# A change to a kernel

A Trainium2 kernel in raw Bass. Each change is traced through the code before it is run; then its result is given, and at the end why.

## The inputs

From the reference program:

~~~python
kernel_name = 'mk_xattn_ffn_d1_seqx_r8_068f8f'
~~~

The reference program's inputs, by name, type and shape:

~~~text
x: float32 [8, 128, 512]
ctx_4096: float32 [8, 128, 512]
L0_xattn_Wq: float32 [512, 4096]
L0_xattn_Wk: float32 [512, 512]
L0_xattn_Wv: float32 [512, 512]
L0_xattn_Wo: float32 [4096, 512]
L0_ffn_w_gate: float32 [1376, 512]
L0_ffn_w_up: float32 [1376, 512]
L0_ffn_w_down: float32 [512, 1376]
~~~

## The kernel

This version passes the check below. Parts that the changes do not touch are left out, as marked.

~~~python
from contextlib import ExitStack
import concourse.bass as bass
from concourse import mybir
F32 = mybir.dt.float32
F16 = mybir.dt.float16
I32 = mybir.dt.int32
ALU = mybir.AluOpType
ACT = mybir.ActivationFunctionType
AX = mybir.AxisListType
P = 128
B, T, H = 8, 128, 512
TOK = B * T
HC = H // P
NG, GH, D = 4, 8, 128
FF = 1376
FT = -(-FF // P)
BLK = 32
QUADS = 16
UNITS = 3 * FT
X_SCALE = 2.0 ** 6
W_SCALE = 2.0 ** 10
QKV_SCALE = 2.0 ** 6
P_SCALE = 2.0 ** 12
PROJ_OUT = QKV_SCALE / (X_SCALE * W_SCALE)
HEAD_OUT = QKV_SCALE / (P_SCALE * QKV_SCALE)
WO_OUT = 1.0 / (QKV_SCALE * W_SCALE)
SCORE = float(D) ** -0.5 / QKV_SCALE ** 2
QMAX = 65535.0
ROUND1 = 1.5 * 2.0 ** 23
SIG_STEPS = 65536.0
WMAX = 7.0
KB = 256
AHEAD = 2
Q_AHEAD = 6
STEPS = NG * QUADS
LATE = STEPS - Q_AHEAD
P_ACT = range(5, 10)
OQ_AT = (0, 5, FT)
X2_AT = {60: (0, 1), 61: (2, 3), 62: (4, 5), 63: (6,)}
EARLY = 4
SLOT_OF = (5, 9, 13, 25)
WO_AT = (1, 2, 3, 4, 5, 6, 13, 14)
WQ_AT = (7, 8, 8, 9, 10, 10, 11, 11)
def units_at(t, stage):
    n = t - stage
    return (EARLY + n // 2,) if n >= 0 and n % 2 == 0 and EARLY + n // 2 < UNITS else ()
def units_in(slot, stage):
    return tuple(v for v, s in enumerate(SLOT_OF) if s + stage == slot)
def wo_at(t):
    g, k = t // QUADS, t % QUADS
    return tuple((g + 1) * GH + j for j in range(GH) if WO_AT[j] == k and g < NG - 1)
def wq_at(t):
    g, k = t // QUADS, t % QUADS
    return tuple((g + 1) * GH + j for j in range(GH) if WQ_AT[j] == k and g < NG - 1)
def build(nc, x, ctx_t, wq, wk, wv, wo, w_units, w_ready, out):
    stack = ExitStack()
    with stack:
        arena = stack.enter_context(nc.sbuf_tensor("arena", [P, 204 * KB], F32))
        def f32(kb, n):
            return arena[:, kb * KB:kb * KB + n]
        def f16(kb, n):
            return arena[:, kb * KB:kb * KB + n // 2].bitcast(F16)
        def small(name, shape, dt=F32):
            return stack.enter_context(nc.sbuf_tensor(name, shape, dt))
        def sem(name):
            return stack.enter_context(nc.semaphore(name))
# ... lines 67 to 90 left out
        up = f32(60, FT * TOK).rearrange("p (t n) -> p t n", t=FT)
        gate = f32(104, FT * TOK).rearrange("p (t n) -> p t n", t=FT)
        oq = f16(104, 2 * FT * TOK).rearrange("p (r t n) -> p r t n", r=2, t=FT)
        wd_s = f16(148, FT * 1024).rearrange("p (u r n) -> p u r n", u=FT, r=2)
        sig = f32(170, 4096).rearrange("p (s n) -> p s n", s=4)
        x2t_i, up_i, gate_i, sig_i = (a.bitcast(I32) for a in (x2t, up, gate, sig))
        ident = small("ident", [P, P])
        warm = small("warm", [P, 512], F16)
# ... lines 99 to 107 left out
        amax = small("amax", [P, 2, 16])
        wscale = small("wscale", [P, 2, 16])
        winv = small("winv", [P, 2, 16])
        stats = small("stats", [P, 5, 2, 2 * FT])
        top = small("top", [P, 4])
        top_i = top[:, :].bitcast(I32)
        y_ext = small("y_ext", [P, B, 2])
        worst = small("worst", [P, 2, 2])
        worst_all = small("worst_all", [P, 2, 2])
        qc = small("qc", [P, 5, 12])
        QX, QG, QU, QP, QO = range(5)
        psum = stack.enter_context(nc.psum_tensor("bank", [P, 8, 512], F32))
        banks = [psum[:, i, :] for i in range(8)]
        SC, OB, YB, QB, WB = 0, 4, 5, 6, 7
# ... lines 122 to 126 left out
        f_loaded, w_stored = sem("f_loaded"), [sem("w_stored0"), sem("w_stored1")]
        wg_loaded, wu_loaded, wd_loaded = sem("wg_loaded"), sem("wu_loaded"), sem("wd_loaded")
        stored = sem("stored")
        ident_set, mhalf_set, warm_set = sem("ident_set"), sem("mhalf_set"), sem("warm_set")
        src_hi, src_lo = sem("src_hi"), sem("src_lo")
        wk_hi, wk_lo, wv_hi, wv_lo = sem("wk_hi"), sem("wk_lo"), sem("wv_hi"), sem("wv_lo")
        kv_mm, kv_hi, kv_free = sem("kv_mm"), sem("kv_hi"), sem("kv_free")
# ... lines 134 to 145 left out
        ln2_stat, ln2_mv, ln2_var, ln2_rstd, ln2_out = (sem(n) for n in ("ln2_stat", "ln2_mv", "ln2_var", "ln2_rstd", "ln2_out"))
        x2_mm, x2_copied, y_ext_out, x2_stat = sem("x2_mm"), sem("x2_copied"), sem("y_ext_out"), sem("x2_stat")
        o_stat = sem("o_stat")
        worst_out, worst_red, q_inv, q_set, dve_chain = (sem(n) for n in ("worst_out", "worst_red", "q_inv", "q_set", "dve_chain"))
        xq_round, xq_clip, xq_hi, xq_lo = (sem(n) for n in ("xq_round", "xq_clip", "xq_hi", "xq_lo"))
        g_mm, g_free, u_mm, u_free = sem("g_mm"), sem("g_free"), sem("u_mm"), sem("u_free")
        g_round, g_clip, sig_out, sig_round, sig_left, sig_clip, gs_out = (
# ... lines 153 to 156 left out
        oq_round, oq_clip, oq_hi, oq_lo = (sem(n) for n in ("oq_round", "oq_clip", "oq_hi", "oq_lo"))
# ... lines 158 to 175 left out
            def load_wq(n):
                if n >= 2:
                    sp.wait_ge(wq_lo, n - 1)
                sp.dma_start(wq_raw[:, n % 2], wq_d[:, :, n * D:(n + 1) * D]).then_inc(wq_loaded[n % 2], 16)
            def load_wo(n):
                if n >= 2:
                    sp.wait_ge(wo_lo, n - 1)
                sp.dma_start(wo_raw[:, n % 2], wo[n * D:(n + 1) * D, :]).then_inc(wo_loaded[n % 2], 16)
            def load_unit(v):
                if v >= 1:
                    sp.wait_ge(w_norm, v)
                sp.dma_start(f_raw, units_d[:, v, :]).then_inc(f_loaded, 16)
            def store_unit(v):
                sp.wait_ge(w_lo, v + 1)
                sp.dma_start(ready_d[:, v, :], f_out[:, v % 2].rearrange("p r n -> p (r n)")).then_inc(w_stored[v % 2], 16)
            def turn_p(t):
                sp.wait_ge(p_lo, t + 1)
                sp.dma_start_transpose(pt_s[:, t % 2].rearrange("p r c (h t) -> p (r c h) t", h=4),
                                       p_16[:, t % 2].rearrange("p r n -> p (r n)")).then_inc(pt_loaded[t % 2], 16)
            def load_turned(dst, u, loaded):
                sp.dma_start_transpose(dst.rearrange("p r (c n) -> p (r c) n", n=P), w_ready[u]).then_inc(loaded, 16)
# ... lines 197 to 246 left out
        def _(pe):
            def three(bank, a, b, chunks, start=True, stop=True):
                last = None
                for c in range(chunks):
                    for n, (i, j) in enumerate(((0, 0), (0, 1), (1, 0))):
                        last = nc.tensor.matmul(bank, a(i, c), b(j, c), start=start and c == 0 and n == 0,
                                                stop=stop and c == chunks - 1 and n == 2)
                return last
            def k_tile(slot, n, half, g):
                pe.wait_ge(kv_free, n)
                three(banks[g][:, :], lambda r, c: wkv_s[:, 0, r, c, g * D:(g + 1) * D],
                      lambda r, c: src_t[:, slot, r, c, half * 512:(half + 1) * 512], HC).then_inc(kv_mm, 1)
            def v_tile(slot, n, tile, j):
                pe.wait_ge(kv_free, n)
                three(banks[j][:, :], lambda r, c: src_t[:, slot, r, c, tile * P:(tile + 1) * P],
                      lambda r, c: wkv_s[:, 1, r, c, :], HC).then_inc(kv_mm, 1)
            def transpose_x(b):
                pe.wait_ge(ln_out, b + 1)
                pe.wait_ge(xt_free, b + 1)
                for c in range(HC):
                    mm = nc.tensor.transpose(banks[4 + b % 4][:, c * P:(c + 1) * P], xln[:, b, c * P:(c + 1) * P], ident[:, :])
                mm.then_inc(xt_mm, 1)
            def keep_warm(n):
                for _ in range(n):
                    nc.tensor.matmul(banks[OB][:, :], warm[:, 0:P], warm[:, :], start=True, stop=True)
# ... lines 272 to 298 left out
            def q_head(f, i):
                h, pair = 2 * (f % 4) + i, f % QUADS // 4
                return three(banks[QB + f % 2][:, i * 256:i * 256 + 256],
                             lambda r, c: wq_s[:, r, c, h * D:(h + 1) * D],
                             lambda r, c: src_t[:, 5, r, c, pair * 256:(pair + 1) * 256], HC)
            def q_first(f):
                if f % QUADS < 4:
                    pe.wait_ge(wq_lo, f // QUADS * GH + 2 * (f % QUADS) + 2)
                if f >= 2:
                    pe.wait_ge(q_lo, f - 1)
                q_head(f, 0)
            def q_second(f):
                q_head(f, 1).then_inc(q_mm, 1)
# ... lines 312 to 326 left out
            def head_out(t):
                g, b = t // QUADS, t % QUADS // 2
                pe.wait_ge(pt_loaded[t % 2], 16 * (t // 2 + 1))
                for c in range(2):
                    for n, (i, r) in enumerate(((0, 0), (0, 1), (1, 0))):
                        mm = nc.tensor.matmul(banks[OB][:, :], kv[:, g + 1, 2 + i, (c * B + b) * P:(c * B + b + 1) * P],
                                              pt_s[:, t % 2, r, c, :], start=c == 0 and n == 0, stop=c == 1 and n == 2)
                mm.then_inc(pv_mm, 1)
            def project(t):
                par, hq = t // QUADS % 2, t % 2
                if t % QUADS == 0:
                    pe.wait_ge(wo_lo, t // QUADS * GH + GH)
                if hq == 0 and t >= 2:
                    pe.wait_ge(y_add, t // 2)
                pe.wait_ge(o_hi, t + 1)
                for hh in range(4):
                    for r in range(2):
                        nc.tensor.matmul(banks[YB][:, :], o_s[:, 0, hh * P:(hh + 1) * P], wo_s[:, par, r, hq * 4 + hh, :],
                                         start=hq == 0 and hh == 0 and r == 0, stop=False)
                pe.wait_ge(o_lo, t + 1)
                for hh in range(4):
                    mm = nc.tensor.matmul(banks[YB][:, :], o_s[:, 1, hh * P:(hh + 1) * P], wo_s[:, par, 0, hq * 4 + hh, :],
                                          start=False, stop=hq == 1 and hh == 3)
                mm.then_inc(wo_mm, 1)
            def transpose_x2(b):
                pe.wait_ge(ln2_out, b + 1)
                if b >= 2:
                    pe.wait_ge(x2_copied, b - 1)
                for c in range(HC):
                    mm = nc.tensor.transpose(banks[QB + b % 2][:, c * P:(c + 1) * P], xln2[:, b, c * P:(c + 1) * P], ident[:, :])
                mm.then_inc(x2_mm, 1)
# ... lines 358 to 388 left out
            project(STEPS - 1)
            keep_warm(12)
            transpose_x2(B - 1)
            keep_warm(14)
            def ffn_part(m, th, t, c):
                for n, (i, j) in enumerate(((0, 0), (0, 1), (1, 0))):
                    mm = nc.tensor.matmul(banks[t % 4][:, :], wgu[:, m * FT + t, i, c * P:(c + 1) * P],
                                          xq[:, j, c, th * 512:(th + 1) * 512],
                                          start=c == 0 and n == 0, stop=c == HC - 1 and n == 2)
                return mm
            def ffn_tiles(m, th, first, mm_sem, free_sem):
                for t in range(first, FT):
                    pe.wait_ge(free_sem, th * FT + t + 1)
                    for c in range(HC):
                        mm = ffn_part(m, th, t, c)
                    mm.then_inc(mm_sem, 1)
# ... lines 405 to 422 left out
            for t in range(4):
                pe.wait_ge(g_free, 2 * FT + min(t, 2) + 1)
                for c in range(HC):
                    mm = ffn_part(1, 0, t, c)
                mm.then_inc(u_mm, 1)
            ffn_tiles(1, 0, 4, u_mm, u_free)
            ffn_tiles(1, 1, 0, u_mm, u_free)
            pe.wait_ge(worst_out, 4)
            keep_warm(16)
            pe.wait_ge(wd_loaded, 16 * FT)
            pe.wait_ge(u_free, 2 * FT + 3)
            for b in range(B):
                if b >= 4:
                    pe.wait_ge(y_ready, b - 3)
                for t in range(FT):
                    if t in OQ_AT:
                        pe.wait_ge(oq_lo, 2 * b + OQ_AT.index(t) + 1)
                    for m, (h, r) in enumerate(((0, 0), (0, 1), (1, 0))):
                        mm = nc.tensor.matmul(banks[b % 4][:, :], oq[:, h, t, b * P:(b + 1) * P], wd_s[:, t, r, :],
                                              start=t == 0 and m == 0, stop=t == FT - 1 and m == 2)
                mm.then_inc(d_mm, 1)
        @block.scalar
        def _(act):
            def hi(dst, src, scale):
                return nc.scalar.activation(dst, src, ACT.Copy, scale=scale)
            def wq_upper(n):
                act.wait_ge(wq_loaded[n % 2], 16 * (n // 2 + 1))
                hi(wq_s[:, 0, :, n % GH * D:(n % GH + 1) * D], wq_raw[:, n % 2], W_SCALE).then_inc(wq_hi, 1)
            def wo_upper(n):
                act.wait_ge(wo_loaded[n % 2], 16 * (n // 2 + 1))
                hi(wo_s[:, n // GH % 2, 0, n % GH, :], wo_raw[:, n % 2], W_SCALE).then_inc(wo_hi, 1)
            def unit_hi(v):
                act.wait_ge(w_dq, v + 1)
                if v >= 2:
                    act.wait_ge(w_stored[v % 2], 16 * (v // 2))
                hi(f_out[:, v % 2, 0], f_w[:, v % 2], W_SCALE).then_inc(w_hi, 1)
            def k_hi(n, src, half, g, bank):
                act.wait_ge(kv_mm, n)
                at = half * 512 + src * TOK
                hi(kv[:, 1 + g, 0, at:at + 512], banks[bank][:, :], PROJ_OUT).then_inc(kv_hi, 1)
            def v_hi(n, col, bank):
                act.wait_ge(kv_mm, n)
                hi(kv[:, 1:5, 2, col:col + P], banks[bank][:, :].rearrange("p (g d) -> p g d", g=NG), PROJ_OUT).then_inc(kv_hi, 1)
            def xt_upper(b):
                act.wait_ge(xt_mm, b + 1)
                hi(src_t[:, 5, 0, :, b * P:(b + 1) * P], banks[4 + b % 4][:, :].rearrange("p (c t) -> p c t", c=HC),
                   X_SCALE).then_inc(xt_hi, 1)
            def q_upper(f):
                act.wait_ge(q_mm, f + 1)
                head = 2 * (f % 4)
                hi(q_s[:, f // 4 % 2, 0, head:head + 2, :], banks[QB + f % 2][:, :].rearrange("p (h t) -> p h t", h=2),
                   PROJ_OUT).then_inc(q_hi, 1)
            def exps(t):
                if t >= 2:
                    act.wait_ge(p_lo, t - 1)
                act.wait_ge(max_out, t + 1)
                for hh in range(4):
                    bank = banks[SC + 2 * (t % 2) + hh // 2]
                    nc.scalar.activation(p_s[:, t % 2, :, hh, :],
                                         bank[:, (hh % 2) * 256:(hh % 2) * 256 + 256].rearrange("p (c t) -> p c t", c=2), ACT.Exp,
                                         bias=nmax[:, hh:hh + 1], scale=SCORE,
                                         accum_out=psums[:, t % 2, hh:hh + 1]).then_inc(exp_out, 1)
            def p_upper(t):
                act.wait_ge(norm_out, t + 1)
                hi(p_16[:, t % 2, 0, :], p_s[:, t % 2].rearrange("p c h t -> p (c h t)"), 1.0).then_inc(p_hi, 1)
            def copy_x2(b):
                act.wait_ge(x2_mm, b + 1)
                nc.scalar.activation(x2t[:, :, b * P:(b + 1) * P], banks[QB + b % 2][:, :].rearrange("p (c t) -> p c t", c=HC),
                                     ACT.Copy, scale=1.0).then_inc(x2_copied, 1)
# ... lines 492 to 548 left out
            def rounded(dst, src, q):
                return nc.scalar.activation(dst, src, ACT.Copy, scale=qc[:, q, 6:7])
            def xq_half(i):
                act.wait_ge(xq_clip, i + 1)
                hi(xq[:, 0, i % HC, (i // HC) * 512:(i // HC) * 512 + 512], x2t[:, i % HC, (i // HC) * 512:(i // HC) * 512 + 512],
                   0.5).then_inc(xq_hi, 1)
# ... lines 555 to 562 left out
            act.wait_ge(q_inv, 2)
            rounded(top_i[:, 0:1], worst_all[:, 0, 0:1], QG).then_inc(top_round, 1)
            for t in range(FT + 1):
                if t < FT:
                    rounded(gate_i[:, t, :], gate[:, t, :], QG).then_inc(g_round, 1)
                if t == 0:
                    act.wait_ge(top_clip, 1)
                    nc.scalar.activation(top[:, 1:2], top[:, 0:1], ACT.Sigmoid, scale=qc[:, QG, 3:4]).then_inc(top_step, 1)
                    act.wait_ge(top_step, 1)
                    nc.scalar.activation(top_i[:, 2:3], top[:, 1:2], ACT.Copy, scale=SIG_STEPS).then_inc(top_step, 1)
                    act.wait_ge(top_step, 2)
                    nc.scalar.activation(top[:, 3:4], top_i[:, 2:3], ACT.Relu, bias=QMAX, scale=-1.0).then_inc(top_step, 1)
                if t >= 1:
                    s, z = (t - 1) % 4, t - 1
                    act.wait_ge(g_clip, z + 1)
                    if z >= 4:
                        act.wait_ge(gs_out, z - 3)
                    nc.scalar.activation(sig[:, s, :], gate[:, z, :], ACT.Sigmoid, scale=qc[:, QG, 3:4]).then_inc(sig_out, 1)
                    act.wait_ge(sig_out, z + 1)
                    nc.scalar.activation(sig_i[:, s, :], sig[:, s, :], ACT.Copy, scale=SIG_STEPS).then_inc(sig_round, 1)
                    act.wait_ge(sig_round, z + 1)
                    nc.scalar.activation(sig[:, s, :], sig_i[:, s, :], ACT.Relu, bias=QMAX, scale=-1.0).then_inc(sig_left, 1)
            act.wait_ge(q_inv, 3)
            for t in range(FT):
                rounded(up_i[:, t, :], up[:, t, :], QU).then_inc(u_round, 1)
                rounded(gate_i[:, t, :], gate[:, t, :], QP).then_inc(p_round, 1)
                if t in P_ACT:
                    n = P_ACT.index(t)
                    act.wait_ge(p_round, t + 1)
                    if n == 0:
                        act.wait_ge(q_set, 3)
                    nc.scalar.activation(gate[:, t, :], gate_i[:, t, :], ACT.Relu, bias=qc[:, QP, 5:6], scale=1.0).then_inc(p_above, 1)
                    act.wait_ge(p_above, n + 1)
                    nc.scalar.activation(gate[:, t, :], gate[:, t, :], ACT.Relu, bias=QMAX, scale=-1.0).then_inc(p_left, 1)
            def oq_half(i):
                b, tiles = i // 2, slice(OQ_AT[i % 2], OQ_AT[i % 2 + 1])
                act.wait_ge(oq_clip, i + 1)
                hi(oq[:, 0, tiles, b * P:(b + 1) * P], up[:, tiles, b * P:(b + 1) * P], 0.5).then_inc(oq_hi, 1)
            act.wait_ge(q_inv, 4)
            for i in range(2 * B):
                b, tiles = i // 2, slice(OQ_AT[i % 2], OQ_AT[i % 2 + 1])
                rounded(up_i[:, tiles, b * P:(b + 1) * P], up[:, tiles, b * P:(b + 1) * P], QO).then_inc(oq_round, 1)
                if i >= 1:
                    oq_half(i - 1)
            oq_half(2 * B - 1)
        @block.vector
        def _(dve):
            def lo(dst, src, part, scale):
                return nc.vector.scalar_tensor_tensor(out=dst, in0=src, scalar=scale, in1=part, op0=ALU.mult, op1=ALU.subtract)
            chained = [0]
            def chain(instruction):
                chained[0] += 1
                instruction.then_inc(dve_chain, 1)
                dve.wait_ge(dve_chain, chained[0])
            dve.sem_inc(kv_free, 4)
            dve.sem_inc(xt_free, 4)
            dve.sem_inc(g_free, 3)
            nc.vector.memset(mhalf[:, :], -0.5).then_inc(mhalf_set, 1)
            def k_lo(n, src, half, g, bank):
                dve.wait_ge(kv_hi, n)
                at = half * 512 + src * TOK
                lo(kv[:, 1 + g, 1, at:at + 512], banks[bank][:, :], kv[:, 1 + g, 0, at:at + 512], PROJ_OUT).then_inc(kv_free, 1)
            def v_lo(n, col, bank):
                dve.wait_ge(kv_hi, n)
                lo(kv[:, 1:5, 3, col:col + P], banks[bank][:, :].rearrange("p (g d) -> p g d", g=NG),
                   kv[:, 1:5, 2, col:col + P], PROJ_OUT).then_inc(kv_free, 1)
            def xt_lower(b):
                dve.wait_ge(xt_hi, b + 1)
                cols = slice(b * P, (b + 1) * P)
                lo(src_t[:, 5, 1, :, cols], banks[4 + b % 4][:, :].rearrange("p (c t) -> p c t", c=HC), src_t[:, 5, 0, :, cols],
                   X_SCALE).then_inc(xt_free, 1)
            def wq_lower(n):
                dve.wait_ge(wq_hi, n + 1)
                at = slice(n % GH * D, (n % GH + 1) * D)
                lo(wq_s[:, 1, :, at], wq_raw[:, n % 2], wq_s[:, 0, :, at], W_SCALE).then_inc(wq_lo, 1)
            def wo_lower(n):
                dve.wait_ge(wo_hi, n + 1)
                par, j = n // GH % 2, n % GH
                lo(wo_s[:, par, 1, j, :], wo_raw[:, n % 2], wo_s[:, par, 0, j, :], W_SCALE).then_inc(wo_lo, 1)
            def q_lower(f):
                dve.wait_ge(q_hi, f + 1)
                buf, head = f // 4 % 2, 2 * (f % 4)
                lo(q_s[:, buf, 1, head:head + 2, :], banks[QB + f % 2][:, :].rearrange("p (h t) -> p h t", h=2),
                   q_s[:, buf, 0, head:head + 2, :], PROJ_OUT).then_inc(q_lo, 1)
            def maxima(t):
                dve.wait_ge(sc_mm, t + 1)
                s = SC + 2 * (t % 2)
                nc.vector.tensor_reduce(nraw[:, :], psum[:, s:s + 2, :].rearrange("p b (h t) -> p (b h) t", h=2),
                                        AX.X, ALU.max, negate=True).then_inc(nraw_out, 1)
                dve.wait_ge(nraw_out, t + 1)
                nc.vector.tensor_scalar(nmax[:, :], nraw[:, :], SCORE, None, ALU.mult).then_inc(max_out, 1)
            def p_lower(t):
                dve.wait_ge(p_hi, t + 1)
                lo(p_16[:, t % 2, 1, :], p_s[:, t % 2].rearrange("p c h t -> p (c h t)"), p_16[:, t % 2, 0, :], 1.0).then_inc(p_lo, 1)
            def reciprocals(t):
                dve.wait_ge(exp_out, 4 * t + 4)
                nc.vector.reciprocal(rsum[:, t % 2, :], psums[:, t % 2, :]).then_inc(rsum_out, 1)
# ... lines 660 to 670 left out
            def unit_round(v):
                w = f_w[:, v % 2, :]
                dve.wait_ge(w_norm, v + 1)
                nc.vector.tensor_scalar(w, w, ROUND1, ROUND1 - WMAX - 1, ALU.add, ALU.max).then_inc(w_clip, 1)
                dve.wait_ge(w_clip, v + 1)
                nc.vector.tensor_scalar(w, w, ROUND1 + WMAX, ROUND1, ALU.min, ALU.subtract).then_inc(w_round, 1)
            def unit_lo(v):
                dve.wait_ge(w_hi, v + 1)
                lo(f_out[:, v % 2, 1], f_w[:, v % 2], f_out[:, v % 2, 0], W_SCALE).then_inc(w_lo, 1)
            def y_extremes(b):
                nc.vector.tensor_reduce(y_ext[:, b, 0:1], y[:, b, :], AX.X, ALU.max)
                nc.vector.tensor_reduce(y_ext[:, b, 1:2], y[:, b, :], AX.X, ALU.min).then_inc(y_ext_out, 1)
            def ln2_stats(b):
                dve.wait_ge(y_add, (NG - 1) * B + b + 1)
                nc.vector.bn_stats(bn[:, b, :], y[:, b, :]).then_inc(ln2_stat, 1)
                dve.wait_ge(ln2_stat, b + 1)
                nc.vector.bn_aggr(mv[:, b, :], bn[:, b, :]).then_inc(ln2_mv, 1)
                dve.wait_ge(ln2_mv, b + 1)
                nc.vector.tensor_scalar(veps[:, b:b + 1], mv[:, b, 1:2], 1e-5, None, ALU.add).then_inc(ln2_var, 1)
                if b == B - 1:
                    y_extremes(b)
            def ln2_apply(b):
                dve.wait_ge(ln2_rstd, b + 1)
                nc.vector.tensor_scalar(xln2[:, b, :], y[:, b, :], mv[:, b, 0:1], rstd[:, b:b + 1], ALU.subtract, ALU.mult).then_inc(ln2_out, 1)
                if b < B - 1:
                    y_extremes(b)
                dve.wait_ge(y_ext_out, b + 1)
                nc.vector.tensor_scalar(stats[:, QX, :, b], y_ext[:, b, :], mv[:, b, 0:1], rstd[:, b:b + 1],
                                        ALU.subtract, ALU.mult).then_inc(x2_stat, 1)
            def add_y(t):
                b = t % QUADS // 2
                dve.wait_ge(wo_mm, t + 1)
                nc.vector.scalar_tensor_tensor(out=y[:, b, :], in0=banks[YB][:, :], scalar=WO_OUT, in1=y[:, b, :],
                                               op0=ALU.mult, op1=ALU.add).then_inc(y_add, 1)
# ... lines 705 to 760 left out
            for t in range(STEPS):
# ... lines 762 to 783 left out
                dve.wait_ge(o_hi, t + 1)
                lo(o_s[:, 1, :], banks[OB][:, :], o_s[:, 0, :], HEAD_OUT).then_inc(o_lo, 1)
                if f < STEPS:
                    q_lower(f)
                if final and t % QUADS >= 2 and t % 2 == 0:
                    ln2_apply(t % QUADS // 2 - 1)
            add_y(STEPS - 1)
            ln2_stats(B - 1)
            ln2_apply(B - 1)
            def quantisers(number, tensors):
                for i, (q, n, _) in enumerate(tensors):
                    if q == QX:
                        nc.vector.tensor_reduce(worst[:, i, 0:1], stats[:, q, 0, 0:n], AX.X, ALU.max)
                        red = nc.vector.tensor_reduce(worst[:, i, 1:2], stats[:, q, 1, 0:n], AX.X, ALU.min, negate=True)
                    elif q == QP:
                        nc.vector.tensor_copy(worst[:, i, 0:1], stats[:, q, 0, 0:1])
                        red = nc.vector.tensor_reduce(worst[:, i, 1:2], stats[:, q, 1, 0:n], AX.X, ALU.max)
                    else:
                        red = nc.vector.tensor_reduce(worst[:, i, :], stats[:, q, :, 0:n], AX.X, ALU.max)
                red.then_inc(worst_out, 1)
                dve.wait_ge(worst_red, number)
                sets = [(qc[:, q, :], worst_all[:, i, :], worth) for i, (q, _, worth) in enumerate(tensors)]
                for c, w, worth in sets:
                    op = nc.vector.tensor_scalar(c[:, 0:2], w, 0.0, worth, ALU.max, ALU.mult)
                chain(op)
                for c, w, worth in sets:
                    op = nc.vector.tensor_tensor(c[:, 2:3], c[:, 0:1], c[:, 1:2], ALU.add)
                chain(op)
                for c, w, worth in sets:
                    op = nc.vector.tensor_scalar(c[:, 3:4], c[:, 2:3], 1.0 / QMAX, 1e-12, ALU.mult, ALU.max)
                chain(op)
                for c, w, worth in sets:
                    op = nc.vector.reciprocal(c[:, 4:5], c[:, 3:4])
                chain(op)
                for (q, _, _), (c, w, worth) in zip(tensors, sets):
                    op = nc.vector.tensor_scalar(c[:, 6:7], c[:, 4:5], worth, -1.0 if q == QP else 1.0, ALU.mult, ALU.mult)
                op.then_inc(q_inv, 1)
                for c, w, worth in sets:
                    op = nc.vector.tensor_scalar(c[:, 5:6], c[:, 1:2], c[:, 4:5], ROUND1, ALU.mult, ALU.add)
                chain(op)
                for c, w, worth in sets:
                    op = nc.vector.tensor_scalar(c[:, 5:6], c[:, 5:6], ROUND1, QMAX, ALU.subtract, ALU.min)
                chain(op)
                for (q, _, _), (c, w, worth) in zip(tensors, sets):
                    nc.vector.tensor_scalar(c[:, 7:8], c[:, 5:6], -1.0, None, ALU.mult)
                    if q == QG:
                        nc.vector.tensor_scalar(c[:, 10:11], c[:, 3:4], 1.0 / SIG_STEPS, None, ALU.mult)
                    elif q == QP:
                        nc.vector.tensor_tensor(c[:, 10:11], c[:, 3:4], qc[:, QU, 3:4], ALU.mult)
                    else:
                        nc.vector.tensor_scalar(c[:, 9:10], c[:, 3:4], 2.0 / W_SCALE, None, ALU.mult)
                    op = nc.vector.tensor_scalar(c[:, 8:9], c[:, 5:6], -1.0, QMAX, ALU.mult, ALU.add)
                op.then_inc(q_set, 1)
                dve.wait_ge(q_set, number)
            def clip(dst, src, q):
                return nc.vector.tensor_scalar(dst, src, qc[:, q, 7:8], qc[:, q, 8:9], ALU.max, ALU.min)
            dve.wait_ge(x2_stat, B)
            quantisers(1, [(QX, B, 1.0)])
            for i in range(2 * HC + 1):
                if i < 2 * HC:
                    c, cols = i % HC, slice((i // HC) * 512, (i // HC) * 512 + 512)
                    dve.wait_ge(xq_round, i + 1)
                    clip(x2t[:, c, cols], x2t_i[:, c, cols], QX).then_inc(xq_clip, 1)
                if i >= 1:
                    c, cols = (i - 1) % HC, slice(((i - 1) // HC) * 512, ((i - 1) // HC) * 512 + 512)
                    dve.wait_ge(xq_hi, i)
                    lo(xq[:, 1, c, cols], x2t[:, c, cols], xq[:, 0, c, cols], 0.5).then_inc(xq_lo, 1)
            def evacuate(dst, q, n, mm_sem, free_sem):
                th, t = n // FT, n % FT
                dve.wait_ge(mm_sem, n + 1)
                nc.vector.tensor_scalar(dst[:, t, th * 512:(th + 1) * 512], banks[t % 4][:, :], 1.0, None,
                                        ALU.mult, ALU.max, accum_out=stats[:, q, 0, n:n + 1])
                nc.vector.tensor_reduce(stats[:, q, 1, n:n + 1], banks[t % 4][:, :], AX.X, ALU.min, negate=True).then_inc(free_sem, 1)
            for n in range(2 * FT):
                evacuate(gate, QG, n, g_mm, g_free)
# ... lines 859 to 861 left out
            dve.wait_ge(top_round, 1)
            clip(top[:, 0:1], top_i[:, 0:1], QG).then_inc(top_clip, 1)
            def gate_clip(t):
                dve.wait_ge(g_round, t + 1)
                clip(gate[:, t, :], gate_i[:, t, :], QG).then_inc(g_clip, 1)
            def gate_product(t):
                dve.wait_ge(sig_clip, t + 1)
                nc.vector.tensor_tensor_reduce(gate[:, t, :], sig[:, t % 4, :], gate[:, t, :], 1.0, 0.0,
                                               ALU.mult, ALU.max, stats[:, QP, 1, t:t + 1]).then_inc(gs_out, 1)
            gate_clip(0)
            for t in range(FT):
# ... lines 873 to 879 left out
                if t == 2:
                    dve.wait_ge(top_step, 3)
                    nc.vector.tensor_scalar(top[:, 3:4], top[:, 3:4], -1.0, QMAX, ALU.mult, ALU.add).then_inc(top_out, 1)
                    dve.wait_ge(top_out, 1)
                    nc.vector.tensor_tensor(stats[:, QP, 0, 0:1], top[:, 3:4], top[:, 0:1], ALU.mult).then_inc(top_out, 1)
                if t == FT - 1:
                    gate_product(t)
# ... lines 887 to 891 left out
            def clips(t):
                dve.wait_ge(u_round, t + 1)
                clip(up[:, t, :], up_i[:, t, :], QU).then_inc(u_clip, 1)
                if t not in P_ACT:
                    dve.wait_ge(p_round, t + 1)
                    clip(gate[:, t, :], gate_i[:, t, :], QP).then_inc(p_clip, 1)
            clips(0)
            for t in range(FT):
                dve.wait_ge(u_clip, t + 1)
                if t in P_ACT:
                    dve.wait_ge(p_back, P_ACT.index(t) + 1)
                else:
                    dve.wait_ge(p_clip, t + 1 - sum(i < t for i in P_ACT))
                nc.vector.tensor_tensor_reduce(up[:, t, :], up[:, t, :], gate[:, t, :], 1.0, 0.0, ALU.mult, ALU.max,
                                               stats[:, QO, 0, t:t + 1]).then_inc(o_prod, 1)
                if t < FT - 1:
                    clips(t + 1)
                dve.wait_ge(o_prod, t + 1)
                nc.vector.tensor_reduce(stats[:, QO, 1, t:t + 1], up[:, t, :], AX.X, ALU.min, negate=True).then_inc(o_stat, 1)
            dve.wait_ge(o_stat, FT)
            quantisers(4, [(QO, FT, qc[:, QP, 10:11])])
            for i in range(2 * B + 6):
                if i < 2 * B:
                    cols, tiles = slice((i // 2) * P, (i // 2 + 1) * P), slice(OQ_AT[i % 2], OQ_AT[i % 2 + 1])
                    dve.wait_ge(oq_round, i + 1)
                    clip(up[:, tiles, cols], up_i[:, tiles, cols], QO).then_inc(oq_clip, 1)
                if 1 <= i <= 2 * B:
                    j = i - 1
                    cols, tiles = slice((j // 2) * P, (j // 2 + 1) * P), slice(OQ_AT[j % 2], OQ_AT[j % 2 + 1])
                    dve.wait_ge(oq_hi, i)
                    lo(oq[:, 1, tiles, cols], up[:, tiles, cols], oq[:, 0, tiles, cols], 0.5).then_inc(oq_lo, 1)
                if i >= 6 and i % 2 == 0:
                    d = (i - 6) // 2
                    dve.wait_ge(d_mm, d + 1)
                    nc.vector.scalar_tensor_tensor(out=y[:, d, :], in0=banks[d % 4][:, :], scalar=qc[:, QO, 9:10], in1=y[:, d, :],
                                                   op0=ALU.mult, op1=ALU.add).then_inc(y_ready, 1)
        @block.gpsimd
        def _(pool):
            nc.gpsimd.memset(ident[:, :], 0.0).then_inc(ident_set, 1)
            nc.gpsimd.memset(warm[:, :], 0.0).then_inc(warm_set, 1)
            pool.wait_ge(ident_set, 1)
            nc.gpsimd.affine_select(out=ident[:, :], in_=ident[:, :], compare_op=ALU.not_equal, fill=1.0, base=0,
                                    pattern=[[-1, P]], channel_multiplier=1).then_inc(ident_set, 1)
            def normalise(t):
                pool.wait_ge(rsum_out, t + 1)
                for hh in range(4):
                    done = nc.gpsimd.tensor_scalar(p_s[:, t % 2, :, hh, :], p_s[:, t % 2, :, hh, :], rsum[:, t % 2, hh:hh + 1], P_SCALE,
                                                   ALU.mult, ALU.mult)
                done.then_inc(norm_out, 1)
            def wq_upper(n):
                j = n % GH
                pool.wait_ge(q_mm, (n // GH - 1) * QUADS + 13 + j // 2)
                pool.wait_ge(wq_loaded[j % 2], 16 * (n // 2 + 1))
                nc.gpsimd.tensor_scalar(wq_s[:, 0, :, j * D:(j + 1) * D], wq_raw[:, j % 2], W_SCALE, 1.0,
                                        ALU.mult, ALU.mult).then_inc(wq_hi, 1)
            def blocks(ap):
                return ap.rearrange("p (n k) -> p n k", k=BLK)
            def spread(scales):
                return scales.unsqueeze(2).to_broadcast([P, H // BLK, BLK])
            def unit_normalise(v):
                s = v % 2
                pool.wait_ge(wscale_out, v + 1)
                if v >= 2:
                    pool.wait_ge(w_lo, v - 1)
                nc.gpsimd.tensor_tensor(blocks(f_w[:, s, :]), blocks(f_raw), spread(winv[:, s, :]), ALU.mult).then_inc(w_norm, 1)
            def unit_dequantise(v):
                w = blocks(f_w[:, v % 2, :])
                pool.wait_ge(w_round, v + 1)
                nc.gpsimd.tensor_tensor(w, w, spread(wscale[:, v % 2, :]), ALU.mult).then_inc(w_dq, 1)
            def ln2_root(b):
                pool.wait_ge(ln2_var, b + 1)
                nc.gpsimd.tensor_tensor(rstd[:, b:b + 1], veps[:, b:b + 1], mhalf[:, b:b + 1], ALU.pow).then_inc(ln2_rstd, 1)
# ... lines 964 to 987 left out
            ln2_root(B - 1)
            def all_reduce(n, m=1):
                pool.wait_ge(worst_out, n)
                nc.gpsimd.partition_all_reduce(worst_all[:, 0:m, :].rearrange("p m n -> p (m n)"),
                                               worst[:, 0:m, :].rearrange("p m n -> p (m n)"), P,
                                               bass.bass_isa.ReduceOp.max).then_inc(worst_red, 1)
            all_reduce(1)
            all_reduce(2)
            for t in range(FT):
                pool.wait_ge(sig_left, t + 1)
                nc.gpsimd.tensor_scalar(sig[:, t % 4, :], sig[:, t % 4, :], 1.0, -QMAX, ALU.mult, ALU.add).then_inc(sig_clip, 1)
            all_reduce(3, 2)
            pool.wait_ge(q_set, 3)
            for n, t in enumerate(P_ACT):
                pool.wait_ge(p_left, n + 1)
                nc.gpsimd.tensor_scalar(gate[:, t, :], gate[:, t, :], -1.0, qc[:, QP, 8:9], ALU.mult, ALU.add).then_inc(p_back, 1)
            all_reduce(4)
def kernel(**inputs):
# ... lines 1006 to 1010 left out
    def padded(w, axis):
        width = [(0, 0), (0, 0)]
        width[axis] = (0, FT * P - FF)
        return _np.pad(w, width)
    gate, up = (padded(given[n], 0).reshape(FT, P, H) for n in ("L0_ffn_w_gate", "L0_ffn_w_up"))
# ... lines 1016 to 1027 left out
    for name, a in laid_out.items():
        arrays[f"in_{name}"] = _np.ascontiguousarray(a)
        args.append(nc.dram_tensor(f"in_{name}", a.shape, _mybir.dt.from_np(a.dtype), kind="ExternalInput").ap())
    args.append(nc.dram_tensor("w_ready", (UNITS, P, 2 * H), F16, kind="Internal").ap())
    args.append(nc.dram_tensor("out_0", (B, T, H), F32, kind="ExternalOutput").ap())
# ... lines 1033 to 1036 left out
~~~

## The check

Each version is built for the chip and then run in the instruction-level simulator with its race detector on. The run must end, and the outputs must be finite and agree with the reference within bounds. A version can fail by a data race, a semaphore race, a deadlock, NaN or inf, wrong values, a read of memory that it has not written, or a refusal by the build. The simulator fills memory that was never written with NaN and refuses most reads of bytes that still belong to an earlier tile.

## Change 1, to the kernel above

~~~diff
--- before.py
+++ after.py
@@ -35,7 +35,7 @@
 STEPS = NG * QUADS
 LATE = STEPS - Q_AHEAD
 P_ACT = range(5, 10)
-OQ_AT = (0, 5, FT)
+OQ_PIECES = [(0, 0, 2), (0, 2, 5), (0, 5, FT)] + [(b, *span) for b in range(1, B) for span in ((0, 5), (5, FT))]
 X2_AT = {60: (0, 1), 61: (2, 3), 62: (4, 5), 63: (6,)}
 EARLY = 4
 SLOT_OF = (5, 9, 13, 25)
@@ -92,6 +92,7 @@
         gate = f32(104, FT * TOK).rearrange("p (t n) -> p t n", t=FT)
         oq = f16(104, 2 * FT * TOK).rearrange("p (r t n) -> p r t n", r=2, t=FT)
         wd_s = f16(148, FT * 1024).rearrange("p (u r n) -> p u r n", u=FT, r=2)
+        ones = f32(178, P)
         sig = f32(170, 4096).rearrange("p (s n) -> p s n", s=4)
         x2t_i, up_i, gate_i, sig_i = (a.bitcast(I32) for a in (x2t, up, gate, sig))
         ident = small("ident", [P, P])
@@ -108,7 +109,8 @@
         amax = small("amax", [P, 2, 16])
         wscale = small("wscale", [P, 2, 16])
         winv = small("winv", [P, 2, 16])
-        stats = small("stats", [P, 5, 2, 2 * FT])
+        stats = small("stats", [P, 5, 2, 2 * FT + 1])
+        x_worst = small("x_worst", [P, 4])
         top = small("top", [P, 4])
         top_i = top[:, :].bitcast(I32)
         y_ext = small("y_ext", [P, B, 2])
@@ -127,7 +129,7 @@
         f_loaded, w_stored = sem("f_loaded"), [sem("w_stored0"), sem("w_stored1")]
         wg_loaded, wu_loaded, wd_loaded = sem("wg_loaded"), sem("wu_loaded"), sem("wd_loaded")
         stored = sem("stored")
-        ident_set, mhalf_set, warm_set = sem("ident_set"), sem("mhalf_set"), sem("warm_set")
+        ident_set, mhalf_set, stats_set, warm_set = sem("ident_set"), sem("mhalf_set"), sem("stats_set"), sem("warm_set")
         src_hi, src_lo = sem("src_hi"), sem("src_lo")
         wk_hi, wk_lo, wv_hi, wv_lo = sem("wk_hi"), sem("wk_lo"), sem("wv_hi"), sem("wv_lo")
         kv_mm, kv_hi, kv_free = sem("kv_mm"), sem("kv_hi"), sem("kv_free")
@@ -146,6 +148,8 @@
         ln2_stat, ln2_mv, ln2_var, ln2_rstd, ln2_out = (sem(n) for n in ("ln2_stat", "ln2_mv", "ln2_var", "ln2_rstd", "ln2_out"))
         x2_mm, x2_copied, y_ext_out, x2_stat = sem("x2_mm"), sem("x2_copied"), sem("y_ext_out"), sem("x2_stat")
         o_stat = sem("o_stat")
+        ones_set = sem("ones_set")
+        x_turned, x_top, x_diag, x_spread = (sem(n) for n in ("x_turned", "x_top", "x_diag", "x_spread"))
         worst_out, worst_red, q_inv, q_set, dve_chain = (sem(n) for n in ("worst_out", "worst_red", "q_inv", "q_set", "dve_chain"))
         xq_round, xq_clip, xq_hi, xq_lo = (sem(n) for n in ("xq_round", "xq_clip", "xq_hi", "xq_lo"))
         g_mm, g_free, u_mm, u_free = sem("g_mm"), sem("g_free"), sem("u_mm"), sem("u_free")
@@ -389,7 +393,12 @@
             project(STEPS - 1)
             keep_warm(12)
             transpose_x2(B - 1)
-            keep_warm(14)
+            pe.wait_ge(worst_out, 1)
+            nc.tensor.transpose(banks[SC][0:2, 0:P], worst[:, 0, :], ident[:, :]).then_inc(x_turned, 1)
+            pe.wait_ge(ones_set, 1)
+            pe.wait_ge(x_diag, 1)
+            nc.tensor.matmul(banks[SC + 1][:, 0:2], ones[0:2, :], x_worst[0:2, 1:3], start=True, stop=True).then_inc(x_spread, 1)
+            keep_warm(12)
             def ffn_part(m, th, t, c):
                 for n, (i, j) in enumerate(((0, 0), (0, 1), (1, 0))):
                     mm = nc.tensor.matmul(banks[t % 4][:, :], wgu[:, m * FT + t, i, c * P:(c + 1) * P],
@@ -435,8 +444,9 @@
                 if b >= 4:
                     pe.wait_ge(y_ready, b - 3)
                 for t in range(FT):
-                    if t in OQ_AT:
-                        pe.wait_ge(oq_lo, 2 * b + OQ_AT.index(t) + 1)
+                    for i, (batch, first, end) in enumerate(OQ_PIECES):
+                        if batch == b and first == t:
+                            pe.wait_ge(oq_lo, i + 1)
                     for m, (h, r) in enumerate(((0, 0), (0, 1), (1, 0))):
                         mm = nc.tensor.matmul(banks[b % 4][:, :], oq[:, h, t, b * P:(b + 1) * P], wd_s[:, t, r, :],
                                               start=t == 0 and m == 0, stop=t == FT - 1 and m == 2)
@@ -582,6 +592,9 @@
                     nc.scalar.activation(sig_i[:, s, :], sig[:, s, :], ACT.Copy, scale=SIG_STEPS).then_inc(sig_round, 1)
                     act.wait_ge(sig_round, z + 1)
                     nc.scalar.activation(sig[:, s, :], sig_i[:, s, :], ACT.Relu, bias=QMAX, scale=-1.0).then_inc(sig_left, 1)
+                    if z == FT - 1:
+                        act.wait_ge(sig_left, FT)
+                        nc.scalar.activation(sig[:, s, :], sig[:, s, :], ACT.Copy, bias=-QMAX, scale=1.0).then_inc(sig_clip, 1)
             act.wait_ge(q_inv, 3)
             for t in range(FT):
                 rounded(up_i[:, t, :], up[:, t, :], QU).then_inc(u_round, 1)
@@ -595,16 +608,15 @@
                     act.wait_ge(p_above, n + 1)
                     nc.scalar.activation(gate[:, t, :], gate[:, t, :], ACT.Relu, bias=QMAX, scale=-1.0).then_inc(p_left, 1)
             def oq_half(i):
-                b, tiles = i // 2, slice(OQ_AT[i % 2], OQ_AT[i % 2 + 1])
+                b, first, end = OQ_PIECES[i]
                 act.wait_ge(oq_clip, i + 1)
-                hi(oq[:, 0, tiles, b * P:(b + 1) * P], up[:, tiles, b * P:(b + 1) * P], 0.5).then_inc(oq_hi, 1)
+                hi(oq[:, 0, first:end, b * P:(b + 1) * P], up[:, first:end, b * P:(b + 1) * P], 0.5).then_inc(oq_hi, 1)
             act.wait_ge(q_inv, 4)
-            for i in range(2 * B):
-                b, tiles = i // 2, slice(OQ_AT[i % 2], OQ_AT[i % 2 + 1])
-                rounded(up_i[:, tiles, b * P:(b + 1) * P], up[:, tiles, b * P:(b + 1) * P], QO).then_inc(oq_round, 1)
+            for i, (b, first, end) in enumerate(OQ_PIECES):
+                rounded(up_i[:, first:end, b * P:(b + 1) * P], up[:, first:end, b * P:(b + 1) * P], QO).then_inc(oq_round, 1)
                 if i >= 1:
                     oq_half(i - 1)
-            oq_half(2 * B - 1)
+            oq_half(len(OQ_PIECES) - 1)
         @block.vector
         def _(dve):
             def lo(dst, src, part, scale):
@@ -618,6 +630,8 @@
             dve.sem_inc(xt_free, 4)
             dve.sem_inc(g_free, 3)
             nc.vector.memset(mhalf[:, :], -0.5).then_inc(mhalf_set, 1)
+            nc.vector.memset(stats[:, :, :, :], 0.0).then_inc(stats_set, 1)
+            dve.wait_ge(stats_set, 1)
             def k_lo(n, src, half, g, bank):
                 dve.wait_ge(kv_hi, n)
                 at = half * 512 + src * TOK
@@ -787,58 +801,68 @@
                     q_lower(f)
                 if final and t % QUADS >= 2 and t % 2 == 0:
                     ln2_apply(t % QUADS // 2 - 1)
+            nc.vector.memset(ones, 1.0).then_inc(ones_set, 1)
             add_y(STEPS - 1)
             ln2_stats(B - 1)
             ln2_apply(B - 1)
             def quantisers(number, tensors):
                 for i, (q, n, _) in enumerate(tensors):
                     if q == QX:
-                        nc.vector.tensor_reduce(worst[:, i, 0:1], stats[:, q, 0, 0:n], AX.X, ALU.max)
-                        red = nc.vector.tensor_reduce(worst[:, i, 1:2], stats[:, q, 1, 0:n], AX.X, ALU.min, negate=True)
+                        nc.vector.tensor_reduce(worst[:, i, 0:1], stats[:, q, 0, 0:n + 1], AX.X, ALU.max)
+                        red = nc.vector.tensor_reduce(worst[:, i, 1:2], stats[:, q, 1, 0:n + 1], AX.X, ALU.min, negate=True)
                     elif q == QP:
-                        nc.vector.tensor_copy(worst[:, i, 0:1], stats[:, q, 0, 0:1])
-                        red = nc.vector.tensor_reduce(worst[:, i, 1:2], stats[:, q, 1, 0:n], AX.X, ALU.max)
+                        nc.vector.tensor_scalar(worst[:, i, 0:1], stats[:, q, 0, 0:1], 0.0, None, ALU.max)
+                        red = nc.vector.tensor_reduce(worst[:, i, 1:2], stats[:, q, 1, 0:n + 1], AX.X, ALU.max)
                     else:
-                        red = nc.vector.tensor_reduce(worst[:, i, :], stats[:, q, :, 0:n], AX.X, ALU.max)
+                        red = nc.vector.tensor_reduce(worst[:, i, :], stats[:, q, :, 0:n + 1], AX.X, ALU.max)
                 red.then_inc(worst_out, 1)
-                dve.wait_ge(worst_red, number)
-                sets = [(qc[:, q, :], worst_all[:, i, :], worth) for i, (q, _, worth) in enumerate(tensors)]
-                for c, w, worth in sets:
-                    op = nc.vector.tensor_scalar(c[:, 0:2], w, 0.0, worth, ALU.max, ALU.mult)
+                if number == 1:
+                    dve.wait_ge(x_turned, 1)
+                    nc.vector.tensor_reduce(x_worst[0:2, 0:1], banks[SC][0:2, 0:P], AX.X, ALU.max).then_inc(x_top, 1)
+                    dve.wait_ge(x_top, 1)
+                    nc.vector.tensor_scalar(x_worst[0:2, 1:3], ident[0:2, 0:2], x_worst[0:2, 0:1], None, ALU.mult).then_inc(x_diag, 1)
+                    dve.wait_ge(x_spread, 1)
+                    chain(nc.vector.tensor_copy(worst_all[:, 0, :], banks[SC + 1][:, 0:2]))
+                else:
+                    dve.wait_ge(worst_red, number - 1)
+                sets = [(qc[:, q, :], worst_all[:, i, :], worth, -1.0 if q == QP else 1.0) for i, (q, _, worth) in enumerate(tensors)]
+                for c, w, worth, sign in sets:
+                    op = nc.vector.tensor_scalar(c[:, 2:3], w[:, 0:1], w[:, 1:2], 1.0 / QMAX, ALU.add, ALU.mult)
                 chain(op)
-                for c, w, worth in sets:
-                    op = nc.vector.tensor_tensor(c[:, 2:3], c[:, 0:1], c[:, 1:2], ALU.add)
+                for c, w, worth, sign in sets:
+                    op = nc.vector.tensor_scalar(c[:, 3:4], c[:, 2:3], worth, 1e-12, ALU.mult, ALU.max)
                 chain(op)
-                for c, w, worth in sets:
-                    op = nc.vector.tensor_scalar(c[:, 3:4], c[:, 2:3], 1.0 / QMAX, 1e-12, ALU.mult, ALU.max)
-                chain(op)
-                for c, w, worth in sets:
+                for c, w, worth, sign in sets:
                     op = nc.vector.reciprocal(c[:, 4:5], c[:, 3:4])
                 chain(op)
-                for (q, _, _), (c, w, worth) in zip(tensors, sets):
-                    op = nc.vector.tensor_scalar(c[:, 6:7], c[:, 4:5], worth, -1.0 if q == QP else 1.0, ALU.mult, ALU.mult)
+                for c, w, worth, sign in sets:
+                    op = nc.vector.tensor_scalar(c[:, 6:7], c[:, 4:5], worth, sign, ALU.mult, ALU.mult)
                 op.then_inc(q_inv, 1)
-                for c, w, worth in sets:
-                    op = nc.vector.tensor_scalar(c[:, 5:6], c[:, 1:2], c[:, 4:5], ROUND1, ALU.mult, ALU.add)
+                for c, w, worth, sign in sets:
+                    op = nc.vector.tensor_scalar(c[:, 4:5], c[:, 4:5], worth, -1.0, ALU.mult, ALU.mult)
                 chain(op)
-                for c, w, worth in sets:
-                    op = nc.vector.tensor_scalar(c[:, 5:6], c[:, 5:6], ROUND1, QMAX, ALU.subtract, ALU.min)
+                for c, w, worth, sign in sets:
+                    op = nc.vector.tensor_scalar(c[:, 5:6], w[:, 1:2], c[:, 4:5], ROUND1, ALU.mult, ALU.add)
                 chain(op)
-                for (q, _, _), (c, w, worth) in zip(tensors, sets):
-                    nc.vector.tensor_scalar(c[:, 7:8], c[:, 5:6], -1.0, None, ALU.mult)
+                for c, w, worth, sign in sets:
+                    op = nc.vector.tensor_scalar(c[:, 7:8], c[:, 5:6], ROUND1, -QMAX, ALU.subtract, ALU.max)
+                chain(op)
+                for (q, _, _), (c, w, worth, sign) in zip(tensors, sets):
+                    nc.vector.tensor_scalar(c[:, 5:6], c[:, 7:8], -1.0, None, ALU.mult)
                     if q == QG:
                         nc.vector.tensor_scalar(c[:, 10:11], c[:, 3:4], 1.0 / SIG_STEPS, None, ALU.mult)
                     elif q == QP:
                         nc.vector.tensor_tensor(c[:, 10:11], c[:, 3:4], qc[:, QU, 3:4], ALU.mult)
                     else:
                         nc.vector.tensor_scalar(c[:, 9:10], c[:, 3:4], 2.0 / W_SCALE, None, ALU.mult)
-                    op = nc.vector.tensor_scalar(c[:, 8:9], c[:, 5:6], -1.0, QMAX, ALU.mult, ALU.add)
+                    op = nc.vector.tensor_scalar(c[:, 8:9], c[:, 7:8], QMAX, None, ALU.add)
                 op.then_inc(q_set, 1)
                 dve.wait_ge(q_set, number)
             def clip(dst, src, q):
                 return nc.vector.tensor_scalar(dst, src, qc[:, q, 7:8], qc[:, q, 8:9], ALU.max, ALU.min)
             dve.wait_ge(x2_stat, B)
-            quantisers(1, [(QX, B, 1.0)])
+            dve.wait_ge(ones_set, 1)
+            quantisers(1, [(QX, B, ones[:, 0:1])])
             for i in range(2 * HC + 1):
                 if i < 2 * HC:
                     c, cols = i % HC, slice((i // HC) * 512, (i // HC) * 512 + 512)
@@ -910,18 +934,19 @@
                 nc.vector.tensor_reduce(stats[:, QO, 1, t:t + 1], up[:, t, :], AX.X, ALU.min, negate=True).then_inc(o_stat, 1)
             dve.wait_ge(o_stat, FT)
             quantisers(4, [(QO, FT, qc[:, QP, 10:11])])
-            for i in range(2 * B + 6):
-                if i < 2 * B:
-                    cols, tiles = slice((i // 2) * P, (i // 2 + 1) * P), slice(OQ_AT[i % 2], OQ_AT[i % 2 + 1])
+            for i in range(len(OQ_PIECES) + 5):
+                if i < len(OQ_PIECES):
+                    b, first, end = OQ_PIECES[i]
+                    cols = slice(b * P, (b + 1) * P)
                     dve.wait_ge(oq_round, i + 1)
-                    clip(up[:, tiles, cols], up_i[:, tiles, cols], QO).then_inc(oq_clip, 1)
-                if 1 <= i <= 2 * B:
-                    j = i - 1
-                    cols, tiles = slice((j // 2) * P, (j // 2 + 1) * P), slice(OQ_AT[j % 2], OQ_AT[j % 2 + 1])
+                    clip(up[:, first:end, cols], up_i[:, first:end, cols], QO).then_inc(oq_clip, 1)
+                if 1 <= i <= len(OQ_PIECES):
+                    b, first, end = OQ_PIECES[i - 1]
+                    cols = slice(b * P, (b + 1) * P)
                     dve.wait_ge(oq_hi, i)
-                    lo(oq[:, 1, tiles, cols], up[:, tiles, cols], oq[:, 0, tiles, cols], 0.5).then_inc(oq_lo, 1)
-                if i >= 6 and i % 2 == 0:
-                    d = (i - 6) // 2
+                    lo(oq[:, 1, first:end, cols], up[:, first:end, cols], oq[:, 0, first:end, cols], 0.5).then_inc(oq_lo, 1)
+                if i >= 7 and i % 2 == 1:
+                    d = (i - 7) // 2
                     dve.wait_ge(d_mm, d + 1)
                     nc.vector.scalar_tensor_tensor(out=y[:, d, :], in0=banks[d % 4][:, :], scalar=qc[:, QO, 9:10], in1=y[:, d, :],
                                                    op0=ALU.mult, op1=ALU.add).then_inc(y_ready, 1)
@@ -991,9 +1016,8 @@
                 nc.gpsimd.partition_all_reduce(worst_all[:, 0:m, :].rearrange("p m n -> p (m n)"),
                                                worst[:, 0:m, :].rearrange("p m n -> p (m n)"), P,
                                                bass.bass_isa.ReduceOp.max).then_inc(worst_red, 1)
-            all_reduce(1)
             all_reduce(2)
-            for t in range(FT):
+            for t in range(FT - 1):
                 pool.wait_ge(sig_left, t + 1)
                 nc.gpsimd.tensor_scalar(sig[:, t % 4, :], sig[:, t % 4, :], 1.0, -QMAX, ALU.mult, ALU.add).then_inc(sig_clip, 1)
             all_reduce(3, 2)
~~~

### Trace

1. The hunks, in order.
 - `OQ_AT` becomes `OQ_PIECES`: 3 pieces for batch 0, two each for batches 1 to 7, so 17.
 - `ones = f32(178, P)` is a new arena view. `stats` grows one column per row and `x_worst` [P,4] is new.
 - New semaphores: `stats_set`, `ones_set`, `x_turned`, `x_top`, `x_diag`, `x_spread`.
 - PE: a transpose of `worst` into bank 0, a K=2 matmul into bank 1, and fewer warm matmuls.
 - PE, ACT and DVE loops over `oq` use `OQ_PIECES`.
 - ACT: the last `sig` tile is clipped by a Copy that increments `sig_clip`. Pool's loop drops to `range(FT - 1)`.
 - DVE: a memset of `stats`, a memset of `ones`, and `quantisers` rewritten.
 - Pool: `all_reduce(1)` is removed.

2. Output pieces. FT = ceil(1376/128) = 11. Pieces 0, 1, 2 are (0,0,2), (0,2,5), (0,5,11); piece 3 is (1,0,5); piece 16 is (7,5,11). PE at b=0 waits for `oq_lo` 1 at t=0, 2 at t=2 and 3 at t=5. At b=7, t=5 it waits for 17. DVE runs i = 0..21; `lo` of piece i-1 runs at i = 1..17, giving 17 increments.

3. Output additions. `if i >= 7 and i % 2 == 1` gives d = 0 at i=7 and d = 7 at i=21. At i=7, pieces 0 to 6 are stored, enough for batch 0. PE at b=4 waits for `y_ready` 1, which d=0 supplies from `d_mm` 1. At i=21 all 17 pieces are long done, so `d_mm` 8 is reachable. No cycle appears.

4. Zero column. `stats` is memset to 0.0 and `dve.wait_ge(stats_set, 1)` follows. QX writes columns 0..7 and reads `0:n + 1` = 0..8, where column 8 stays zero. With n = 22, `evacuate` writes 0..21 and column 22 is zero. QO and QP write 0..10 and column 11 is zero. Each maximum is thereby clamped at zero, which replaces the removed `ALU.max` with 0.0. For QX the second row is -min(min, 0), so it is also non-negative. The single QP top value is clamped by `tensor_scalar(..., 0.0, None, ALU.max)`.

5. Cross-partition maximum on PE. `worst[:, 0, :]` is [128,2], so the transpose fills `banks[SC][0:2, 0:P]`. DVE waits for `x_turned` 1, reduces to `x_worst[0:2, 0:1]`, waits for `x_top`, and writes a 2x2 diagonal from `ident[0:2, 0:2]`. The matmul with `ones[0:2, :]` gives out[m,n] = x_worst[n] in bank 1 on all 128 partitions. As the Trainium skill's tensor-engine page puts it, the product is lhsT.T @ rhs; that fits. DVE copies bank 1 to SBUF after `x_spread`. Every operand sits in a memory its engine can use.

6. Does another engine hold bank 0 or 1 then? The scores in them were read by `exps`, whose completion DVE awaits through `exp_out` in `reciprocals`; PE starts only after `worst_out` 1. The next FFN matmul needs `xq`, which derives from `q_inv` 1, issued after the bank 1 copy. Those orderings pass through DVE, so the banks are clear. `keep_warm` writes bank 4 only.

7. `ones` at 178 KiB falls inside `sig` slot 2 (178 to 182 KiB). `wd_s` is 22 KiB from 148 and ends at 170. ACT writes `sig` only after `act.wait_ge(q_inv, 2)`, after all reads of `ones`. Which older tensor occupied 178 KiB is in left-out lines; nothing printed decides it.

8. `worst_red` counts. With the first reduction gone, `all_reduce(2)` raises it to 1, and DVE waits for `number - 1`: 1, 2, 3 for numbers 2, 3, 4. Pool writes `worst_all` only after `worst_out` 2, behind DVE's first uses. Consistent.

9. Quantiser arithmetic. Column 3 is max((w0 + w1)/QMAX * worth, 1e-12), column 6 is ±worth/scale, column 4 becomes -worth/scale, and column 7 is max(round(-w1*worth/scale), -QMAX). Column 5 is its negative and column 8 is column 7 + QMAX. Column 4 apart, these equal the old values up to rounding. `chain` guards the next reader of column 4 after its overwrite.

10. `sig_clip` now has two producers. Pool: `for t in range(FT - 1):` waits `sig_left` t+1, then `.then_inc(sig_clip, 1)`, for t = 0..9. ACT: `if z == FT - 1:` waits `sig_left` 11, then also `.then_inc(sig_clip, 1)`. The consumer is `dve.wait_ge(sig_clip, t + 1)` in `gate_product(t)`. The total is 11, so the last wait closes. The question is whether ACT's increment can arrive before Pool's tenth.

11. At z=9 ACT raises `sig_left` to 10, and Pool may begin tile 9. ACT goes on at z=10: it waits for `g_clip` 11 and for `gs_out` z-3 = 7, then runs Sigmoid, Copy, Relu and the new Copy, each waiting only on ACT's own semaphores. `gs_out` 7 proves products 0 to 6, hence only seven Pool increments. No wait on ACT names Pool's work on tiles 7, 8 or 9 directly.

12. Could `g_clip` 11 supply the order through DVE? The loop body is partly left out. `gate_clip(0)` stands before the loop and `if t == FT - 1: gate_product(t)` inside it, the shape in which clips run one tile ahead and products lag. For ACT to be ordered behind Pool's tile 9, `gate_product(9)` would have to precede `gate_clip(10)`. No printed line says so.

13. With Pool held at tile 9, `sig_clip` reads 9. ACT's Copy makes it 10, and DVE's wait for 10 in `gate_product(9)` passes on ACT's increment while Pool still rewrites `sig[:, 1, :]`. The usual schedule has Pool ahead, but a counter met by either of two engines proves nothing about tile 9. By contrast `wq_hi`, also raised by ACT and Pool, has Pool held behind `q_mm` values that follow the earlier heads. The Trainium skill's overview states that engines run in parallel and synchronise only through semaphores, so nothing else supplies the order.

14. The Copy itself: `bias=-QMAX, scale=1.0` equals Pool's `1.0, -QMAX`, and its input is awaited by `act.wait_ge(sig_left, FT)`. Its value is correct; only its signal is at fault.

15. Weighing. The piece tables, zero column, matmul broadcast and `worst_red` renumbering hold. The `ones` location rests partly on unseen lines. The shared `sig_clip` is a fault on the printed code: the wait for 10 can be met by Pool's tenth increment or by ACT's. The accompanying data race on `sig` slot 1 follows from the same ambiguity. The forecast is a reported semaphore race on `sig_clip`.

Verdict before the run: it fails with a semaphore race (chance of passing: 9 in 100).

### Result

The version failed with a semaphore race.

~~~text
SemaphoreRace: Activation (I-7102) increments semaphore 207:sig_clip from 10 to 11 and is not ordered after DVE (I-9076)'s wait for it >= 9, which can be met by Pool (I-9918) (incremented it to 9) and also by this update: on hardware the wait may pass after either.
~~~

## Trying a fix

Steps 10 to 13 found it: ACT's final Copy shares `sig_clip` with Pool. Step 13 names the wait for 10; the message shows DVE's wait for 9, met by Pool, equally exposed to ACT's 10-to-11 update. A repair must count ACT's clip elsewhere; `sig_left` has only ACT as printed producer.

~~~diff
--- before.py
+++ after.py
@@ -595,5 +595,5 @@
                     if z == FT - 1:
                         act.wait_ge(sig_left, FT)
-                        nc.scalar.activation(sig[:, s, :], sig[:, s, :], ACT.Copy, bias=-QMAX, scale=1.0).then_inc(sig_clip, 1)
+                        nc.scalar.activation(sig[:, s, :], sig[:, s, :], ACT.Copy, bias=-QMAX, scale=1.0).then_inc(sig_left, 1)
             act.wait_ge(q_inv, 3)
             for t in range(FT):
@@ -890,5 +890,8 @@
                 clip(gate[:, t, :], gate_i[:, t, :], QG).then_inc(g_clip, 1)
             def gate_product(t):
-                dve.wait_ge(sig_clip, t + 1)
+                if t == FT - 1:
+                    dve.wait_ge(sig_left, FT + 1)
+                else:
+                    dve.wait_ge(sig_clip, t + 1)
                 nc.vector.tensor_tensor_reduce(gate[:, t, :], sig[:, t % 4, :], gate[:, t, :], 1.0, 0.0,
                                                ALU.mult, ALU.max, stats[:, QP, 1, t:t + 1]).then_inc(gs_out, 1)
~~~

Pool alone now raises `sig_clip`, to 10, and `gate_product` waits for at most 10. The Copy follows ACT's wait for `sig_left` 11 and raises it to 12, which only the last product awaits. Pool's waits stop at 10, and every increment comes from ACT in order. The risks are a left-out wait for `sig_clip` 11, which is unlikely, and a later fault in the third quantiser round or the output pieces; both counts close there. Chance of passing: 85 in 100.

The patched version passed the check.

The run bears out the cause: with ACT's last clip counted on `sig_left`, the check passes, though the patched version was not run on a chip. The patch cures the fault: `sig_clip` counts Pool alone among the printed lines, and the last product waits for 12, which only ACT's Copy supplies. The clip stays on ACT, so nothing of the change is given up. That a repair must count ACT's clip elsewhere was too strict: a wait on ACT for `sig_clip` 10 before the Copy's increment would also order that increment after those that the earlier waits count, though that version was not run. The wait for `sig_clip` 11 called unlikely was a guess at left-out lines.

## Why change 1 failed

For a wait for at least a count, an increment that it did not count is safe when ordered after the wait or after the increments that it counted; this is how the check treats semaphores. ACT's was ordered after neither. Before the change Pool was the only printed producer over all `FT` tiles, so its own order protected each wait. On a chip, DVE could multiply an unfinished `sig` tile; that timing was not run.

The trace in hindsight. Steps 10 to 13 decided it and hold. Step 13 worked the product of tile 9; the message names the one before it, by the same mechanism. That the wait for 8 is not the one named rests on the left-out loop body; likely `gate_clip(10)` comes after `gate_product(7)` in DVE's order. Step 12 rightly left that open; the result settles that `g_clip` 11 does not order ACT behind `gate_product(8)`. Step 7's doubt about the older tenant of `ones` is closed as to the check, since the patched version keeps `ones`. Step 13's remark on `wq_hi` rested partly on left-out lines.

To carry over. When a second engine comes to raise a semaphore that waits already count on, list every wait that the new increment could meet early, and check that this increment is ordered after each such wait or after the increments that the wait counts.
